# A change to a kernel

A Trainium2 kernel in raw Bass. Each change is traced through the code before it is run; then its result is given, and at the end why.

## The inputs

The reference program's inputs, by name, type and shape:

~~~text
x: float32 [16, 512, 512]
ctx_768: float32 [16, 120, 384]
g_xattn: float32 [1]
g_ffn: float32 [1]
L0_xattn_Wq: float32 [512, 512]
L0_xattn_bq: float32 [512]
L0_xattn_Wk: float32 [384, 512]
L0_xattn_bk: float32 [512]
L0_xattn_Wv: float32 [384, 512]
L0_xattn_bv: float32 [512]
L0_xattn_Wo: float32 [512, 512]
L0_xattn_bo: float32 [512]
L0_ffn_weight_q: int8 [512, 512]
L0_ffn_weight_scale: float32 [512]
L0_ffn_bias: float32 [512]
~~~

## The kernel

This version passes the check below. Parts that the changes do not touch are left out, as marked.

~~~python
from contextlib import ExitStack
import numpy as np
import concourse.bass as bass
from concourse import mybir
ALU = mybir.AluOpType
ACT = mybir.ActivationFunctionType
AX = mybir.AxisListType
F32 = mybir.dt.float32
F32R = mybir.dt.float32r
BF16 = mybir.dt.bfloat16
I8 = mybir.dt.int8
I32 = mybir.dt.int32
P = 128
HEADS = 16
DH = 32
ROWG = P // DH
BANK = 512
# ... lines 18 to 21 left out
def nth(n, per, k=0):
    return n * per + k + 1
def gated_layer(nc, x, x_t, ctx_t, consts_f32, consts_bf16, consts_pick, g_xattn, g_ffn, wq, bq, wk, bk, wv, bv, wo, bo,
                wq8, w_scale, w_bias, out):
    B, S, D = x.shape
    PAIRS, _, CT, KEYS2 = ctx_t.shape
    KEYS = KEYS2 // 2
    QT = S // P
    DT = D // P
    SCALE = float(DH) ** -0.5
    assert S == BANK and D == BANK and QT == 4 and DT == 4 and HEADS == DT * ROWG and B == 2 * PAIRS and B >= 4
    x_v = x.rearrange("b (t p) d -> b t p d", t=QT)
    out_v = out.rearrange("b (t p) d -> b t p d", t=QT)
    rstd_rows = nc.dram_tensor("rstd_rows", (2, S), F32).ap()
    rstd_v = rstd_rows.rearrange("h (p t) -> h p t", t=QT)
    q_rows = nc.dram_tensor("q_rows", (DT, 2, P, S), F32).ap()
    k_rows = nc.dram_tensor("k_rows", (2, 2, DT, P, KEYS2), F32).ap()
    with ExitStack() as ctx:
# ... lines 40 to 43 left out
        def sem(name):
            return ctx.enter_context(nc.semaphore(name))
        ident_r = sb("ident_r", [P, P], F32R)
        ident_b = sb("ident_b", [P, P], BF16)
        ones_f = sb("ones_f", [P, DH])
# ... lines 49 to 51 left out
        wk_hi, wk_lo = sb("wk_hi", [P, CT, D], F32R), sb("wk_lo", [P, CT, D], F32R)
        wv_hi, wv_lo = sb("wv_hi", [P, CT, D], F32R), sb("wv_lo", [P, CT, D], F32R)
# ... lines 54 to 61 left out
        rstd_b = sb("rstd_b", [P, S])
        xt = sb("xt", [P, DT, S])
        xt_hi, xt_lo = sb("xt_hi", [P, DT, S], F32R), sb("xt_lo", [P, DT, S], F32R)
        ctx_sb = sb("ctx_sb", [P, CT, KEYS2])
        ctx_hi, ctx_lo = sb("ctx_hi", [P, CT, KEYS2], F32R), sb("ctx_lo", [P, CT, KEYS2], F32R)
        q_sb = [sb(f"q_sb{i}", [P, S]) for i in range(2)]
        q_parts, k_parts = sb("q_parts", [P, 2, S], F32R), sb("k_parts", [P, 2, KEYS2], F32R)
        q_stack = [sb(f"q_stack{i}", [P, ROWG, S], F32R) for i in range(2)]
        k_stack = sb("k_stack", [P, HEADS, KEYS], F32R)
        k_sb = [sb(f"k_sb{i}", [P, DT, KEYS2]) for i in range(2)]
        v_sb = [sb(f"v_sb{i}", [P, D]) for i in range(3)]
        row_max = sb("row_max", [P, QT * ROWG, DT])
        max_sp = sb("max_sp", [P, QT, P], F32R)
        probs = sb("probs", [P, ROWG, S])
        inv_sum = sb("inv_sum", [P, S])
        on = sb("on", [P, S])
        with nc.sbuf_tensor("u_tail", [P, CT, D], F32) as u_tail:
            pass
        o_hi0, o_lo0 = sb("o_hi0", [P, DT - 1, S], F32R), sb("o_lo0", [P, DT - 1, S], F32R)
        with nc.sbuf_tensor("wk_stage", [P, CT, D], F32) as wk_stage:
            pass
        o_hi1, o_lo1 = sb("o_hi1", [P, DT - 1, S], F32R), sb("o_lo1", [P, DT - 1, S], F32R)
        o_hi_end, o_lo_end = sb("o_hi_end", [P, S], F32R), sb("o_lo_end", [P, S], F32R)
        o_hi = [[tile[:, c] for c in range(DT - 1)] + [o_hi_end[:]] for tile in (o_hi0, o_hi1)]
        o_lo = [[tile[:, c] for c in range(DT - 1)] + [o_lo_end[:]] for tile in (o_lo0, o_lo1)]
# ... lines 87 to 95 left out
        scores = ps("scores", [P, ROWG, BANK])
        pv_ps, sum_ps = ps("pv_ps", [P, BANK]), ps("sum_ps", [P, BANK])
        bank_a, bank_b = ps("bank_a", [P, BANK]), ps("bank_b", [P, BANK])
# ... lines 99 to 117 left out
        wk_hi_done, wk_lo_done = sem("wk_hi_done"), sem("wk_lo_done")
        wo_gated, wo_hi_done, wo_lo_done = sem("wo_gated"), sem("wo_hi_done"), sem("wo_lo_done")
        rows_ready, bias_folded = sem("rows_ready"), sem("bias_folded")
        x_stats, x_mean, x_pool = sem("x_stats"), sem("x_mean"), sem("x_pool")
        x_scaled, xt_hi_done, x_split = sem("x_scaled"), sem("xt_hi_done"), sem("x_split")
        ctx_hi_done, ctx_split = sem("ctx_hi_done"), sem("ctx_split")
# ... lines 124 to 130 stand in the diff
        a_done, max_done = sem("a_done"), sem("max_done")
        max_hi_done, max_split = sem("max_hi_done"), sem("max_split")
        max_turned, max_copied = sem("max_turned"), sem("max_copied")
        s_done, p_ready, pv_done = sem("s_done"), sem("p_ready"), sem("pv_done")
        sum_done = sem("sum_done")
# ... lines 136 to 152 left out
        wq_stage, wv_stage, wo_stage = probs, x1[1][:, 0:CT], x1[0]
# ... lines 154 to 157 left out
        MAX_HI, MAX_LO = slice(P - 2 * HEADS, P - HEADS), slice(P - HEADS, P)
        STRIPS = [slice(r * DH, (r + 1) * DH) for r in range(ROWG)]
        def is_batch(n):
            return 0 <= n < B
        def k_of(i):
            return i // 2 * 2 + 2
        def keys_of(n):
            return slice((n % 2) * KEYS, (n % 2 + 1) * KEYS)
        def key_tiles(n):
# ... lines 167 to 172 stand in the diff
            tile = o_lo0[:, j] if j < DT - 1 else o_lo_end[:]
            return tile[:, 0:2 * KEYS2].rearrange("p (h k) -> p h k", h=2)
        def x1_of(n):
            return x1[n % 2]
        def flat(tile):
# ... lines 178 to 180 left out
        zt_own = flat(k_sb[1 - LAST // 2 % 2])[:, 0:D].bitcast(BF16)
# ... lines 182 to 184 left out
        u_last = [u_tail[:, c] for c in range(CT)] + [rstd_b[:]]
        @block.sync
        def _(sp):
            def load(landed, dst, src):
                sp.dma_start(dst, src).then_inc(landed, 16)
            def rows(w):
                return w.rearrange("(c p) n -> p c n", p=P)
            def load_x(n, t):
                if n == 1 and t >= 2:
                    load(x1st_landed[t - 2], cen[:, t - 2, 0:D], x_v[n, t])
                else:
                    sp.wait_ge(x_stats, nth(0, QT, t) if n == 1 else nth(n, QT, t) - 2)
                    load(x_landed[t % 2], x_in[:, t % 2], x_v[n, t])
            def load_xt(n):
                if n > 0:
                    sp.wait_ge(x_split, nth(n - 1, DT, 3))
                if n == 1:
                    sp.wait_ge(q_done, nth(0, DT, 0))
                load(xt_landed, xt[:], x_t[n])
            def store_rstd(n):
                sp.wait_ge(x_pool, nth(n, 2, 1))
                sp.dma_start(rstd_v[n % 2], ln_rstd[:]).then_inc(rstd_stored, 16)
            def load_rstd(n):
                sp.wait_ge(rstd_stored, 16 * (n - 1))
                sp.wait_ge(x_scaled, nth(n - 2, DT, 3))
                load(rstd_landed, rstd_b[:], rstd_rows[n % 2].partition_broadcast(P))
            def load_residual(n, t):
                if n > 1:
                    sp.wait_ge(out_stored[n % 2][t], 16 * (n // 2))
                if n == 0:
                    sp.wait_ge(wo_lo_done, 2)
                    sp.wait_ge(bv_ready, 1)
                load(r_landed[n % 2][t], x1_of(n)[:, t], x_v[n, t])
            def load_ctx(pair):
                if pair == 1:
                    sp.wait_ge(k_done, nth(0, DT, 3))
                if pair > 0:
                    sp.wait_ge(ctx_split, pair)
                load(ctx_landed, ctx_sb[:], ctx_t[pair])
            def store_q(n, j):
# ... lines 225 to 233 stand in the diff
                    load(q_stacked[j % 2], q_stack[j % 2][STRIPS[block]].bitcast(F32),
                         q_rows[j, part].rearrange("(r d) s -> d r s", d=DH))
            def store_k(pair, j):
                sp.wait_ge(k_split, nth(pair, DT, j))
                if pair > 1:
                    sp.wait_ge(k_stacked[j // 2], 48 * (2 * (pair - 1)))
                sp.dma_start(k_rows[pair % 2, :, j].rearrange("h p k -> p h k"),
                             k_parts_of(pair, j).bitcast(F32)).then_inc(k_stored[j // 2], 16)
            def stack_k(n, h):
                sp.wait_ge(k_stored[h], 16 * nth(n // 2, 2, 1))
                if n > 0:
                    sp.wait_ge(s_done, nth(n - 1, DT, 2 * h + 1))
                heads = slice(h * HEADS // 2, (h + 1) * HEADS // 2)
# ... lines 247 to 258 stand in the diff
            for c in range(DT):
                load(wq_landed[c], wq_stage[:, c], rows(wq)[:, c])
            load_ctx(0)
            load(wk_landed[0], wk_stage[:, :, 0:D // 2], rows(wk)[:, :, 0:D // 2])
            load(wk_landed[1], wk_stage[:, :, D // 2:D], rows(wk)[:, :, D // 2:D])
            load_xt(0)
            for t in range(QT):
                load(x0_landed[t], x0_stage[t], x_v[0, t])
            load(bk_landed, bk_c[:], bk)
            load(bq_landed, bq_c[:], bq)
            load(gates_landed, gates[:, 0:1], g_xattn.partition_broadcast(P))
            load(gates_landed, gates[:, 1:2], g_ffn.partition_broadcast(P))
            for t in range(QT):
                load_x(1, t)
            load(wv_landed, wv_stage, rows(wv))
            load(wo_landed, wo_stage[:], rows(wo))
            load(bv_landed, bv_c[:], bv)
            load_xt(1)
            sp.wait_ge(x_stats, nth(0, QT, 3))
            load(rest_landed, u_sb[:].bitcast(I32), rows(wq8))
            load(rest_landed, gbo_r[:], bo.partition_broadcast(P))
# ... lines 280 to 299 stand in the diff
            load_rstd(2)
# ... lines 301 to 353 stand in the diff
                if is_batch(f):
                    load_rstd(f)
                    load_xt(f)
            for i in range(0, B):
                step(i)
            for t in range(QT):
                store(B - 2, t)
            store(LAST, 0)
            for t in range(QT):
                sp.wait_ge(out_stored[0][t], 16 * (B // 2))
                sp.wait_ge(out_stored[1][t], 16 * (B // 2 - (t in ADDED_LAST)))
            sp.wait_ge(last_stored, 16 * len(ADDED_LAST))
        @block.tensor
        def _(pe):
# ... lines 368 to 375 left out
            def project_q(n, j, bank, chunks=range(DT)):
                cols = slice(j * P, (j + 1) * P)
# ... lines 378 to 392 left out
            def project_k_whole(j, bank):
                pe.wait_ge(ctx_landed, 16)
                pe.wait_ge(wk_landed[j // 2], 16)
                for c in range(CT):
                    ins = pe.matmul(bank[:, 0:KEYS2], wk_stage[:, c, j * P:(j + 1) * P], ctx_sb[:, c],
                                    start=c == 0, stop=c == CT - 1)
                ins.then_inc(k_done, 1)
            def project_k(pair, j, bank):
                cols, half = slice(j * P, (j + 1) * P), slice(j % 2 * KEYS2, (j % 2 + 1) * KEYS2)
                pe.wait_ge(ctx_split, pair + 1)
                for c in range(CT):
                    ins = three(bank[:, half], (wk_hi[:, c, cols], wk_lo[:, c, cols]), (ctx_hi[:, c], ctx_lo[:, c]),
                                c == 0, c == CT - 1)
                ins.then_inc(k_done, 1)
            def project_v(n, bank, chunks=range(CT)):
                pe.wait_ge(ctx_split, n // 2 + 1)
                for c in chunks:
                    ins = three(bank[0:KEYS, :], (ctx_hi[:, c, keys_of(n)], ctx_lo[:, c, keys_of(n)]),
                                (wv_hi[:, c], wv_lo[:, c]), c == 0, c == CT - 1)
                    if c == CT - 1:
                        ins.then_inc(v_done, 1)
            def scores_by_query(n, j):
                pe.wait_ge(q_ready, nth(n, DT, j))
                pe.wait_ge(k_ready, nth(n // 2, DT, j))
                for t in range(QT):
                    for r in range(ROWG):
                        ins = pe.matmul(scores[:, r, t * KEYS:(t + 1) * KEYS],
                                        q_of(n, j)[STRIPS[r], t * P:(t + 1) * P],
                                        k_sb[n // 2 % 2][STRIPS[r], j, keys_of(n)], start=True, stop=True)
                ins.then_inc(a_done, 1)
            def turn_max(n, bank):
                pe.wait_ge(max_split, nth(n, 1))
                for t in range(QT):
                    ins = pe.matmul(bank[:, t * P:(t + 1) * P], max_sp[:, t], ident_r[:], start=True, stop=True)
                ins.then_inc(max_turned, 1)
# ... lines 428 to 438 stand in the diff
                pe.wait_ge(p_ready, nth(i, DT, j))
                if i > 0 or j > 0:
                    pe.wait_ge(o_norm, nth(i, DT, j) - 1)
                for r in range(ROWG):
                    ins = pe.matmul(sum_ps[STRIPS[r], :], ones_f[0:KEYS, :], probs[0:KEYS, r], start=True, stop=True)
                ins.then_inc(sum_done, 1)
                for r in range(ROWG):
                    h = slice((j * ROWG + r) * DH, (j * ROWG + r + 1) * DH)
                    ins = pe.matmul(pv_ps[STRIPS[r], :], v_sb[i % 3][0:KEYS, h], probs[0:KEYS, r], start=True, stop=True)
                ins.then_inc(pv_done, 1)
            def add_heads(m, t, c, bank):
                toks = slice(t * P, (t + 1) * P)
# ... lines 451 to 485 left out
            def spread_rstd(n):
# ... lines 487 to 489 left out
                for t in range(QT):
                    ins = pe.transpose(sum_ps[:, t * P:(t + 1) * P], ln_rstd[:, t:t + 1].broadcast_to([P, P]), ident_r[:].bitcast(F32))
                ins.then_inc(rstd_spread, 1)
            def fold_bias(bank, chunks):
                pe.wait_ge(wo_gated, 1)
                pe.wait_ge(bv_landed, 16)
                for c in chunks:
                    ins = pe.matmul(bank[:], bv_c[:, c:c + 1].broadcast_to([P, P]), wo_stage[:, c],
# ... lines 498 to 500 left out
            def step(i):
# ... lines 502 to 593 left out
                turn_max(b, sum_ps)
# ... lines 595 to 605 left out
            def last_step():
# ... lines 607 to 645 left out
                turn_z(m, 1, sum_ps)
                project_o(i, 3, scores[:, 3])
            def turns_and_layers():
# ... lines 649 to 661 left out
                last_layer(1, sum_ps)
# ... lines 663 to 690 left out
            pe.wait_ge(wv_lo_done, CT)
# ... lines 692 to 695 left out
            project_v(0, bank_a, range(2, CT))
            project_v(1, bank_b, range(CT - 1))
            pe.wait_ge(wq_centred, DT)
            turn_max(0, pv_ps)
            project_v(1, bank_b, range(CT - 1, CT))
            pe.wait_ge(pick_ready, 1)
            pe.wait_ge(rstd_copied, 1)
            pe.wait_ge(wk_lo_done, CT)
# ... lines 704 to 710 left out
        def _(act):
            def load(landed, dst, src):
                act.dma_start(dst, src).then_inc(landed, 16)
            def high_x(n, c):
# ... lines 715 to 719 left out
                act.activation(xt_hi[:, c], xt[:, c], ACT.Copy).then_inc(xt_hi_done, 1)
            def high_wq(c):
                act.wait_ge(wq_centred, c + 1)
                act.activation(wq_hi[:, c], wq_stage[:, c], ACT.Copy).then_inc(wq_hi_done, 1)
            def high_ctx(pair):
                act.wait_ge(ctx_landed, 16 * (pair + 1))
                if pair > 0:
                    act.wait_ge(v_done, nth(2 * pair - 1, 1))
                act.activation(flat(ctx_hi), flat(ctx_sb), ACT.Copy).then_inc(ctx_hi_done, 1)
            def bias_k(pair, j, bank):
                half = 0 if pair == 0 else j % 2
                act.wait_ge(k_done, nth(pair, DT, j if pair == 0 else j // 2 * 2 + 1))
                act.activation(k_sb[pair % 2][:, j], bank[:, half * KEYS2:(half + 1) * KEYS2], ACT.Identity,
                               bias=bk_c[:, j:j + 1]).then_inc(k_ready, 1)
            def bias_q(n, j, bank):
                act.wait_ge(q_split, nth(n, DT, j) - 2)
                act.wait_ge(q_done, nth(n, DT, j))
                act.activation(q_of(n, j), bank[:], ACT.Identity, bias=bq_c[:, j:j + 1]).then_inc(q_ready, 1)
            def bias_q0(j):
                act.wait_ge(q0_scaled, j + 1)
# ... lines 740 to 748 stand in the diff
                    act.wait_ge(k_stored[(j - 1) // 2 % 2], 16 * (2 * pair + (j > 0) * (1 + (j == 2))))
                act.activation(k_parts_of(pair, j)[:, 0], k_sb[pair % 2][:, j], ACT.Copy).then_inc(k_hi_done, 1)
            def copy_v(n, bank):
                act.wait_ge(v_done, nth(n, 1))
                act.activation(v_sb[n % 3][0:KEYS], bank[0:KEYS], ACT.Copy).then_inc(v_ready, 1)
            def high_max(n):
                act.wait_ge(max_done, nth(n, DT, 3))
                act.activation(max_sp[:, :, MAX_HI], row_max[:].rearrange("p (t r) j -> p t (r j)", r=ROWG),
# ... lines 757 to 764 stand in the diff
                    act.wait_ge(pv_done, nth(i, DT, j) - 1)
                act.activation(probs[0:KEYS], scores[0:KEYS], ACT.Exp, scale=SCALE).then_inc(p_ready, 1)
            def log_sums(i, j):
                act.wait_ge(sum_done, nth(i, DT, j))
                if i > 0 or j > 0:
                    act.wait_ge(o_norm, nth(i, DT, j) - 1)
                act.activation(inv_sum[:], sum_ps[:], ACT.Ln).then_inc(log_done, 1)
# ... lines 772 to 774 left out
            def high_o(i, j):
# ... lines 776 to 780 left out
                act.activation(o_hi[i % 2][j], on[:], ACT.Copy).then_inc(o_hi_done, 1)
# ... lines 782 to 791 left out
            def integers(m, t):
# ... lines 793 to 795 left out
                act.activation(z_b[t % 2][:], cen[:, t % 2, 0:D], ACT.Copy, bias=-MAGIC).then_inc(z_ready, 1)
# ... lines 797 to 804 left out
            def integers_last(t):
                act.wait_ge(scaled, nth(LAST, QT, t))
                act.activation(z_last[t], cen_last[t], ACT.Copy, bias=-MAGIC).then_inc(z_ready, 1)
            def copy_zt_own(m, h, bank):
                act.wait_ge(z_turned, nth(m, 2, h))
                act.activation(zt_own, bank[:].bitcast(BF16), ACT.Copy).then_inc(zt_ready, 1)
            def copy_zt_last(t, bank):
                act.wait_ge(last_turned, t + 1)
                act.activation(zt_last[t], bank[:].bitcast(BF16)[:, 0:D], ACT.Copy).then_inc(last_zt, 1)
            def copy_zt(m, h, bank):
# ... lines 815 to 817 left out
                act.activation(zt[:].rearrange("p t c s -> p (t c s)"), bank[:].bitcast(BF16), ACT.Copy).then_inc(zt_ready, 1)
            def step(i):
                e, m, b, n = i - 2, i - 1, i + 1, i + 2
                keys_next = is_batch(n) and n % 2 == 0
                values_next = is_batch(n) and n % 2 == 1
                pair = n // 2
                exponentials(i, 0)
                if is_batch(e):
# ... lines 826 to 837 stand in the diff
                if values_next and i > 1:
                    copy_v(n - 1, bank_b)
                high_o(i, 0)
                if is_batch(e):
# ... lines 842 to 846 left out
                if is_batch(b):
                    bias_q(b, 1, bank_b)
                if i == 0:
                    act.wait_ge(wo_gated, 1)
# ... lines 851 to 876 stand in the diff
                if i == 0:
# ... lines 878 to 883 stand in the diff
                exponentials(i, 3)
                if is_batch(m):
                    centre(m, 2)
                if is_batch(b):
# ... lines 888 to 893 stand in the diff
                invert_sums(i, 3)
                if is_batch(n):
                    high_x(n, 1)
                if is_batch(b):
# ... lines 898 to 910 stand in the diff
                if values_next:
                    copy_v(n, bank_a)
                    if is_batch(n + 1):
                        high_ctx(pair + 1)
# ... lines 915 to 921 stand in the diff
                exponentials(i, 1)
                quant_round(e, 2)
                quant_round(e, 3)
                high_o(i, 0)
# ... lines 926 to 952 left out
            def turns_and_layers():
# ... lines 954 to 957 left out
                copy_zt_own(LAST - 1, 1, sum_ps)
# ... lines 959 to 973 left out
            load(ident_landed, ident_stage, consts_f32)
            load(picks_landed, picks[:], consts_pick)
            act.preload_act_table_set("natural_log_exp_and_others")
            act.wait_ge(ident_landed, 16)
            act.activation(ident_r[:], ident_stage, ACT.Copy).then_inc(ident_ready, 1)
# ... lines 979 to 983 left out
            for c in range(DT):
                bias_k(0, c, scores[:, c])
            high_ctx(0)
            for c in range(CT):
# ... lines 988 to 1001 stand in the diff
            act.activation(gates[:], gates[:], ACT.Tanh).then_inc(gates_ready, 1)
            act.preload_act_table_set("natural_log_exp_and_others")
            bias_q0(2)
            split_high(0, 1)
            bias_q0(3)
            act.wait_ge(rstd_spread, 2)
            act.activation(rstd_b[:].rearrange("q (p t) -> q t p", t=QT), sum_ps[:].rearrange("q (t p) -> q t p", t=QT),
                           ACT.Copy).then_inc(rstd_copied, 1)
            high_x(1, 0)
            copy_v(0, bank_a)
            high_max(0)
            high_x(1, 1)
            copy_max(0, pv_ps)
            high_x(1, 2)
            copy_v(1, bank_b)
            high_x(1, 3)
            split_high(0, 2)
# ... lines 1019 to 1024 left out
        def _(dve):
# ... lines 1026 to 1040 left out
            def scale_q0(j, bank):
                dve.wait_ge(rstd0_copied, 1)
                dve.wait_ge(q_done, nth(0, DT, j))
                dve.tensor_tensor(q_of(0, j), bank[:], rstd0[:], ALU.mult).then_inc(q0_scaled, 1)
            def centre_wq(c):
                dve.wait_ge(wq_mean, 1)
                dve.tensor_tensor(wq_stage[:, c], wq_stage[:, c], pv_ps[:], ALU.subtract).then_inc(wq_centred, 1)
# ... lines 1048 to 1055 left out
            def low_x(n, c):
                dve.wait_ge(xt_hi_done, nth(n, DT, c))
                dve.tensor_tensor(xt_lo[:, c], xt[:, c], xt_hi[:, c].bitcast(F32), ALU.subtract).then_inc(x_split, 1)
            def low_ctx(pair):
                dve.wait_ge(ctx_hi_done, pair + 1)
                dve.tensor_tensor(flat(ctx_lo), flat(ctx_sb), flat(ctx_hi).bitcast(F32), ALU.subtract).then_inc(ctx_split, 1)
            def maxima(n, j):
# ... lines 1063 to 1065 left out
                dve.tensor_reduce(row_max[:].rearrange("p (t r) j -> p r t j", r=ROWG)[:, :, :, j],
                                  scores[:, :, 0:QT * KEYS].rearrange("p r (t k) -> p r t k", t=QT),
                                  AX.X, ALU.max).then_inc(max_done, 1)
            def low_max(n):
                dve.wait_ge(max_hi_done, nth(n, 1))
                dve.tensor_tensor(max_sp[:, :, MAX_LO], row_max[:].rearrange("p (t r) j -> p t (r j)", r=ROWG),
                                  max_sp[:, :, MAX_HI].bitcast(F32), ALU.subtract).then_inc(max_split, 1)
            def split_low(n, j):
                dve.wait_ge(q_hi_done, nth(n, DT, j))
                dve.tensor_tensor(q_parts[:, 1], q_of(n, j), q_parts[:, 0].bitcast(F32), ALU.subtract).then_inc(q_split, 1)
            def split_low_k(pair, j):
                dve.wait_ge(k_hi_done, nth(pair, DT, j))
                parts = k_parts_of(pair, j)
                dve.tensor_tensor(parts[:, 1], k_sb[pair % 2][:, j], parts[:, 0].bitcast(F32),
                                  ALU.subtract).then_inc(k_split, 1)
# ... lines 1081 to 1100 left out
            def quant_factors(m, h):
                two = slice(2 * h, 2 * h + 2)
# ... lines 1103 to 1107 left out
                dve.reciprocal(q_rec[:, two], q_unit[:, two]).then_inc(q_steps, 1)
            def low_o_last():
                dve.wait_ge(o_hi_done, nth(LAST, DT, DT - 1))
                dve.tensor_tensor(o_lo[LAST % 2][DT - 1], on[:], o_hi[LAST % 2][DT - 1].bitcast(F32),
                                  ALU.subtract).then_inc(o_last_split, 1)
# ... lines 1113 to 1116 left out
            def quant_factors_last(t):
                one = slice(t, t + 1)
# ... lines 1119 to 1145 left out
            def step(i):
# ... lines 1147 to 1149 left out
                if i > 0 and is_batch(f):
                    x_statistics(f, 0)
                if keys_next and i > 0:
                    low_ctx(pair)
                if is_batch(e):
# ... lines 1155 to 1178 stand in the diff
                    x_statistics(3, 0)
                    x_statistics(3, 1)
                if is_batch(e):
                    dequantise(e, 2, bank_a)
# ... lines 1183 to 1199 stand in the diff
                    dequantise(e, 3, bank_b)
                if i == 0:
                    x_statistics(3, 2)
                    gate_rows()
                if is_batch(m):
                    residual(m, 2, bank_a)
                if is_batch(m):
# ... lines 1207 to 1217 stand in the diff
                if is_batch(b):
                    low_max(b)
                normalise_o(i, 3)
                if i == 0:
                    fold_rows(bank_b)
                if is_batch(n):
                    low_x(n, 0)
                if is_batch(m):
                    residual(m, 3, bank_b)
                if is_batch(n):
                    low_x(n, 1)
                    low_x(n, 2)
# ... lines 1230 to 1237 stand in the diff
                    dve.tensor_copy(flat(w8_b), w8_stage).then_inc(rows_ready, 1)
# ... lines 1239 to 1245 stand in the diff
                normalise_o(i, 0)
                residual(m, 0, bank_b)
                x1_statistics(m, 0)
                residual(m, 1, bank_a)
                x1_statistics(m, 1)
# ... lines 1251 to 1266 left out
            def turns_and_layers():
# ... lines 1268 to 1289 left out
                dequantise_own(LAST, 1, sum_ps)
# ... lines 1291 to 1301 left out
            dve.tensor_scalar(k_stack[STRIPS[3]], picks[STRIPS[3]].unsqueeze(2).broadcast_to([DH, HEADS, KEYS]), -1.0, None,
# ... lines 1303 to 1309 left out
            x_statistics(1, 0)
            scale_q0(0, bank_a)
            x_statistics(1, 1)
            scale_q0(1, bank_b)
            low_ctx(0)
# ... lines 1315 to 1330 stand in the diff
            low_x(1, 3)
# ... lines 1332 to 1338 stand in the diff
            for i in range(0, LAST):
                step(i)
            last_step()
            turns_and_layers()
        @block.gpsimd
        def _(pool):
# ... lines 1345 to 1353 left out
            def scale_x(n, c):
                if n > 1:
                    pool.wait_ge(rstd_landed, 16 * (n - 1))
                else:
                    pool.wait_ge(rstd_copied, 1)
                pool.wait_ge(xt_landed, 16 * (n + 1))
# ... lines 1360 to 1365 stand in the diff
                pool.tensor_scalar(x1_var[:, two], x1_mv[:, two, 1], LN_EPS, 1.0, ALU.add, ALU.mult).then_inc(x1_pool, 1)
                pool.wait_ge(x1_pool, nth(m, 8, 4 * h))
                pool.tensor_tensor(x1_rstd[:, two], x1_var[:, two], half_neg[:, two], ALU.pow).then_inc(x1_pool, 1)
                pool.wait_ge(x1_pool, nth(m, 8, 4 * h + 1))
                pool.tensor_tensor(x1_std[:, two], x1_var[:, two], x1_rstd[:, two], ALU.mult).then_inc(x1_pool, 1)
# ... lines 1371 to 1373 left out
                pool.tensor_scalar(cen[:, :, D], x1_std[:, two], Q_EPS, 1.0, ALU.mult, ALU.mult).then_inc(x1_pool, 1)
            def deviation_last(t):
                one = slice(t, t + 1)
# ... lines 1377 to 1380 left out
            def quant_units(m, h):
                two = slice(2 * h, 2 * h + 2)
                pool.wait_ge(amax_done, nth(m, QT, 2 * h + 1))
                pool.tensor_tensor(q_xs[:, two], q_amax[:, two], x1_rstd[:, two], ALU.mult).then_inc(xs_ready, 1)
# ... lines 1385 to 1387 left out
            def low_o(i, j):
                pool.wait_ge(o_hi_done, nth(i, DT, j))
                pool.tensor_tensor(o_lo[i % 2][j], on[:], o_hi[i % 2][j].bitcast(F32), ALU.subtract).then_inc(o_split, 1)
            def low_wo(c):
                pool.wait_ge(wo_hi_done, 1)
                pool.tensor_tensor(wo_lo[:, c], wo_stage[:, c], wo_hi[:, c].bitcast(F32), ALU.subtract).then_inc(wo_lo_done, 1)
# ... lines 1394 to 1404 left out
            def step(i):
# ... lines 1406 to 1410 left out
                if i == 0:
                    x_rstds(2)
                    low_wo(slice(0, 1))
# ... lines 1414 to 1416 left out
                if i == 0:
                    low_wo(slice(1, DT))
# ... lines 1419 to 1494 left out
            for c in range(DT):
                pool.wait_ge(wq_hi_done, c + 1)
                pool.tensor_tensor(wq_lo[:, c], wq_stage[:, c], wq_hi[:, c].bitcast(F32), ALU.subtract).then_inc(wq_lo_done, 1)
            x_rstds(0)
            for c in range(CT):
                pool.wait_ge(wk_hi_done, c + 1)
                pool.tensor_tensor(wk_lo[:, c], wk_stage[:, c], wk_hi[:, c].bitcast(F32), ALU.subtract).then_inc(wk_lo_done, 1)
# ... lines 1502 to 1510 stand in the diff
            turns_and_layers()
def kernel(x, ctx_768, g_xattn, g_ffn, L0_xattn_Wq, L0_xattn_bq, L0_xattn_Wk, L0_xattn_bk, L0_xattn_Wv, L0_xattn_bv,
           L0_xattn_Wo, L0_xattn_bo, L0_ffn_weight_q, L0_ffn_weight_scale, L0_ffn_bias):
    import ml_dtypes
    import concourse.bacc as bacc
# ... lines 1516 to 1519 left out
    B, KEYS, DC = ctx_768.shape
    DT = x.shape[2] // P
# ... lines 1522 to 1525 left out
    arrays = dict(
        x=c(x), x_t=x_t, ctx_t=ctx_t, consts_f32=np.eye(P, dtype=np.float32), consts_bf16=np.eye(P, dtype=ml_dtypes.bfloat16),
        consts_pick=c(np.tile(np.eye(P // 8).reshape(ROWG, DT, ROWG, DT).transpose(0, 1, 3, 2).reshape(P // 8, P // 8), (8, 1)).astype(np.float32)),
# ... lines 1529 to 1539 left out
~~~

## The check

Each version is built for the chip and then run in the instruction-level simulator with its race detector on. The run must end, and the outputs must be finite and agree with the reference within bounds. A version can fail by a data race, a semaphore race, a deadlock, NaN or inf, wrong values, a read of memory that it has not written, or a refusal by the build. The simulator fills memory that was never written with NaN and refuses most reads of bytes that still belong to an earlier tile. The race detector takes semaphore waits and drains, with what follows from them, as order. Queue order serves between TensorE's matmuls and transposes, except in the row-tile case below; on another engine it does not order a compute instruction's write after an earlier compute instruction's read, whatever the distance. It also counts as data races, when nothing orders them, two engines on one PSUM bank and 32-partition quadrant, reads included; two matmuls from different row tiles of one tiling mode into one bank and quadrant; and two Pool instructions in which different Q7 cores both read or both write the same 16 partitions, the cores being counted from each operand's start partition. A wait on an engine's compute instruction covers its earlier compute instructions. Most reads of SBUF or PSUM bytes last written under another tensor's name are refused, padding included.

## Change 1, to the kernel above

~~~diff
--- before.py
+++ after.py
@@ -124,7 +124,7 @@
         k_done, k_ready = sem("k_done"), sem("k_ready")
         q_done, q_ready = sem("q_done"), sem("q_ready")
         q_hi_done, q_split, k_hi_done, k_split = sem("q_hi_done"), sem("q_split"), sem("k_hi_done"), sem("k_split")
-        q_stored, q_stacked = sem("q_stored"), [sem(f"q_stacked{i}") for i in range(2)]
+        q_stored, q_stacked = [sem(f"q_stored{j}") for j in range(DT)], [sem(f"q_stacked{i}") for i in range(2)]
         k_stored, k_stacked = [sem(f"k_stored{h}") for h in range(2)], [sem(f"k_stacked{h}") for h in range(2)]
         max_spread = sem("max_spread")
         v_done, v_ready = sem("v_done"), sem("v_ready")
@@ -167,6 +167,10 @@
             return n // 2, 2 * (n % 2), 2 * (n % 2) + 1
         def q_of(n, j):
             return u_tail[:, j - 1] if n == 0 and j >= 2 else q_sb[j % 2][:]
+        def q_parts_of(n, j):
+            if n > 0 or j >= 2:
+                return q_parts[:]
+            return (o_lo1 if j == 0 else o_hi1)[:, 0:2]
         def k_parts_of(pair, j):
             if pair > 0:
                 return k_parts[:]
@@ -225,9 +229,9 @@
                 sp.wait_ge(q_split, nth(n, DT, j))
                 if n > 0:
                     sp.wait_ge(q_stacked[j % 2], 48 * nth(n - 1, 2, j // 2))
-                sp.dma_start(q_rows[j].rearrange("h p s -> p h s"), q_parts[:].bitcast(F32)).then_inc(q_stored, 16)
+                sp.dma_start(q_rows[j].rearrange("h p s -> p h s"), q_parts_of(n, j).bitcast(F32)).then_inc(q_stored[j], 16)
             def stack_q(n, j):
-                sp.wait_ge(q_stored, 16 * nth(n, DT, j))
+                sp.wait_ge(q_stored[j], 16 * (n + 1))
                 if n > 0 or j >= 2:
                     sp.wait_ge(s_done, nth(n, DT, j) - 2)
                 for block, part in enumerate((0, 1, 0)):
@@ -247,12 +251,6 @@
                 for block, part in enumerate((0, 0, 1)):
                     rows_of = k_rows[n // 2 % 2, part, 2 * h:2 * h + 2].rearrange("j (r d) k -> d (j r) k", d=DH)
                     load(k_stacked[h], k_stack[STRIPS[block], heads].bitcast(F32), rows_of[:, :, keys_of(n)])
-            def spread_max(n):
-                sp.wait_ge(max_copied, nth(n, 1))
-                if n > 0:
-                    sp.wait_ge(s_done, nth(n - 1, DT, 3))
-                top = q_stack[0][STRIPS[3], 0:1].bitcast(F32)
-                load(max_spread, q_stack[1][STRIPS[3]].bitcast(F32), top.broadcast_to([DH, ROWG, S]))
             def store(n, t):
                 sp.wait_ge(out_ready, nth(n, QT, t))
                 sp.dma_start(out_v[n, t], x1_of(n)[:, t]).then_inc(out_stored[n % 2][t], 16)
@@ -280,20 +278,23 @@
             load(rest_landed, gws_r[:], w_scale.partition_broadcast(P))
             load(rest_landed, gbias_r[:], w_bias.partition_broadcast(P))
             load(rest_landed, ident_b[:], consts_bf16)
-            for j in range(DT):
-                store_k(0, j)
+            load_ctx(1)
+            load_x(2, 0)
+            store_k(0, 0)
+            store_k(0, 1)
             store_q(0, 0)
+            load_x(2, 1)
             stack_k(0, 0)
+            store_q(0, 1)
+            stack_q(0, 0)
+            store_k(0, 2)
+            store_k(0, 3)
+            stack_q(0, 1)
             stack_k(0, 1)
-            stack_q(0, 0)
-            load_x(2, 0)
-            load_x(2, 1)
-            load_ctx(1)
-            store_q(0, 1)
-            stack_q(0, 1)
             store_q(0, 2)
             load_x(2, 2)
             load_x(2, 3)
+            store_q(0, 3)
             load_x(3, 0)
             load_x(3, 1)
             store_rstd(2)
@@ -301,53 +302,53 @@
             load_xt(2)
             def step(i):
                 e, b, n, f = i - 2, i + 1, i + 2, i + 3
-                spread_max(i)
+                stack_q(i, 2)
                 if is_batch(e):
                     store(e, 0)
                 if is_batch(f):
                     load_x(f, 2)
-                if i > 0:
-                    store_q(i, 2)
-                stack_q(i, 2)
-                if is_batch(e):
-                    store(e, 1)
+                if is_batch(b):
+                    store_q(b, 0)
                 if i > 0:
                     load_residual(i, 0)
-                store_q(i, 3)
+                stack_q(i, 3)
+                if is_batch(b):
+                    stack_k(b, 0)
+                if is_batch(e):
+                    store(e, 1)
                 if is_batch(f):
                     load_x(f, 3)
+                if is_batch(b):
+                    store_q(b, 1)
                 if i > 0:
                     load_residual(i, 1)
                 if is_batch(b):
-                    stack_k(b, 0)
-                stack_q(i, 3)
+                    stack_q(b, 0)
                 if is_batch(k_of(i)):
                     store_k(k_of(i) // 2, 2 * (i % 2))
                 if is_batch(e):
                     store(e, 2)
-                if is_batch(b):
-                    store_q(b, 0)
                 if is_batch(f + 1):
                     load_x(f + 1, 0)
+                if is_batch(b):
+                    store_q(b, 2)
+                if is_batch(b):
+                    stack_q(b, 1)
                 if is_batch(k_of(i)):
                     store_k(k_of(i) // 2, 2 * (i % 2) + 1)
-                if is_batch(b):
-                    stack_q(b, 0)
                 if is_batch(e):
                     store(e, 3)
-                if is_batch(b):
-                    stack_k(b, 1)
-                    store_q(b, 1)
                 if i == 0:
                     load_residual(i, 0)
                     load_residual(i, 1)
                 load_residual(i, 2)
+                if is_batch(b):
+                    store_q(b, 3)
+                    stack_k(b, 1)
                 if is_batch(f):
                     store_rstd(f)
                 if is_batch(f + 1):
                     load_x(f + 1, 1)
-                if is_batch(b):
-                    stack_q(b, 1)
                 load_residual(i, 3)
                 if is_batch(n) and n % 2 == 0 and n // 2 + 1 < PAIRS:
                     load_ctx(n // 2 + 1)
@@ -428,11 +429,11 @@
             def scores_by_key(i, j):
                 pe.wait_ge(q_stacked[j % 2], 48 * nth(i, 2, j // 2))
                 pe.wait_ge(k_stacked[j // 2], 48 * nth(i, 1))
-                if j == 0:
-                    pe.wait_ge(max_copied, nth(i, 1))
                 if j == 1:
-                    pe.wait_ge(max_spread, 16 * nth(i, 1))
+                    pe.wait_ge(max_spread, nth(i, 1))
                 for r in range(ROWG):
+                    if j == 0 and r % 2 == 0:
+                        pe.wait_ge(max_copied, nth(i, 2, r // 2))
                     ins = pe.matmul(scores[0:KEYS, r], k_stack[:, j * ROWG + r], q_stack[j % 2][:, r], start=True, stop=True)
                 ins.then_inc(s_done, 1)
             def attend(i, j):
@@ -740,9 +741,11 @@
                 act.activation(q_of(0, j), q_of(0, j), ACT.Identity, bias=bq_c[:, j:j + 1]).then_inc(q_ready, 1)
             def split_high(n, j):
                 act.wait_ge(q_ready, nth(n, DT, j))
-                if n > 0 or j > 0:
-                    act.wait_ge(q_stored, 16 * (nth(n, DT, j) - 1))
-                act.activation(q_parts[:, 0], q_of(n, j), ACT.Copy).then_inc(q_hi_done, 1)
+                if n == 0 and j == 1:
+                    act.wait_ge(wk_lo_done, CT)
+                if n > 0 or j == 3:
+                    act.wait_ge(q_stored[(j - 1) % DT], 16 * (n + (j > 0)))
+                act.activation(q_parts_of(n, j)[:, 0], q_of(n, j), ACT.Copy).then_inc(q_hi_done, 1)
             def split_high_k(pair, j):
                 act.wait_ge(k_ready, nth(pair, DT, j))
                 if pair > 0:
@@ -757,8 +760,12 @@
                                ACT.Copy).then_inc(max_hi_done, 1)
             def copy_max(n, bank):
                 act.wait_ge(max_turned, nth(n, 1))
-                act.activation(q_stack[0][STRIPS[3]], bank[STRIPS[3]].unsqueeze(1).broadcast_to([DH, ROWG, S]),
-                               ACT.Copy).then_inc(max_copied, 1)
+                for two in (slice(0, 2), slice(2, 4)):
+                    act.activation(q_stack[0][STRIPS[3], two], bank[STRIPS[3]].unsqueeze(1).broadcast_to([DH, 2, S]),
+                                   ACT.Copy).then_inc(max_copied, 1)
+            def spread_max(n):
+                act.wait_ge(max_copied, nth(n, 2, 1))
+                act.activation(q_stack[1][STRIPS[3]], q_stack[0][STRIPS[3]], ACT.Copy).then_inc(max_spread, 1)
             def exponentials(i, j):
                 act.wait_ge(s_done, nth(i, DT, j))
                 if i > 0 or j > 0:
@@ -826,12 +833,16 @@
                     centre(e, 3)
                 if is_batch(b):
                     bias_q(b, 0, bank_b)
+                if i == 0:
+                    split_high(0, 3)
+                if is_batch(b):
+                    split_high(b, 0)
                 log_sums(i, 0)
                 invert_sums(i, 0)
+                spread_max(i)
                 if is_batch(e):
                     quant_round(e, 2)
                     quant_round(e, 3)
-                split_high(i, 3)
                 if keys_next:
                     bias_k(pair, 0, bank_b)
                     bias_k(pair, 1, bank_b)
@@ -851,26 +862,23 @@
                     act.activation(flat(wo_hi), flat(wo_stage), ACT.Copy).then_inc(wo_hi_done, 1)
                 if is_batch(e):
                     copy_zt(e, 1, bank_a)
+                if is_batch(b):
+                    split_high(b, 1)
                 log_sums(i, 1)
                 invert_sums(i, 1)
-                if is_batch(b):
-                    split_high(b, 0)
+                if i == 0:
+                    copy_v(2, bank_a)
                 if is_batch(k_of(i)):
                     split_high_k(k_of(i) // 2, 2 * (i % 2))
-                if i == 0:
-                    copy_v(2, bank_a)
                 high_o(i, 1)
                 exponentials(i, 2)
                 if is_batch(m):
                     centre(m, 1)
                 if is_batch(b):
                     bias_q(b, 2, bank_a)
+                    split_high(b, 2)
                 log_sums(i, 2)
                 invert_sums(i, 2)
-                if is_batch(b):
-                    split_high(b, 1)
-                if is_batch(k_of(i)):
-                    split_high_k(k_of(i) // 2, 2 * (i % 2) + 1)
                 if is_batch(m):
                     quant_round(m, 0)
                     quant_round(m, 1)
@@ -878,6 +886,8 @@
                     bias_k(pair, 2, bank_a)
                     bias_k(pair, 3, bank_a)
                 high_o(i, 2)
+                if is_batch(k_of(i)):
+                    split_high_k(k_of(i) // 2, 2 * (i % 2) + 1)
                 if is_batch(m):
                     integers(m, 0)
                     integers(m, 1)
@@ -888,6 +898,8 @@
                     bias_q(b, 3, bank_b)
                 if is_batch(m):
                     copy_zt(m, 0, bank_a)
+                if is_batch(b):
+                    split_high(b, 3)
                 if is_batch(n):
                     high_x(n, 0)
                 log_sums(i, 3)
@@ -898,13 +910,11 @@
                     high_max(b)
                 if is_batch(n):
                     high_x(n, 2)
+                if is_batch(b):
+                    copy_max(b, sum_ps)
                 high_o(i, 3)
-                if is_batch(b):
-                    copy_max(b, sum_ps)
                 if is_batch(n):
                     high_x(n, 3)
-                if is_batch(b):
-                    split_high(b, 2)
                 if keys_next and i > 0:
                     bias_k(pair, 2, bank_a)
                     bias_k(pair, 3, bank_a)
@@ -915,7 +925,7 @@
             def last_step():
                 i, m, e = LAST, LAST - 1, LAST - 2
                 exponentials(i, 0)
-                split_high(i, 3)
+                spread_max(i)
                 centre(e, 3)
                 log_sums(i, 0)
                 invert_sums(i, 0)
@@ -988,14 +998,16 @@
                 act.activation(wk_hi[:, c], wk_stage[:, c], ACT.Copy).then_inc(wk_hi_done, 1)
             act.wait_ge(rstd_spread, 1)
             act.activation(rstd0[:], sum_ps[:], ACT.Copy).then_inc(rstd0_copied, 1)
+            split_high_k(0, 0)
+            split_high_k(0, 1)
             act.wait_ge(bq_landed, 16)
             bias_q0(0)
+            split_high_k(0, 2)
+            split_high_k(0, 3)
             act.wait_ge(wv_landed, 16)
             act.activation(wv_hi[:, 0], wv_stage[:, 0], ACT.Copy).then_inc(wv_hi_done, 1)
             bias_q0(1)
             split_high(0, 0)
-            for j in range(DT):
-                split_high_k(0, j)
             for c in range(1, CT):
                 act.activation(wv_hi[:, c], wv_stage[:, c], ACT.Copy).then_inc(wv_hi_done, 1)
             act.wait_ge(gates_landed, 32)
@@ -1155,24 +1167,24 @@
                     quant_max(e, 2)
                     quant_max(e, 3)
                     quant_factors(e, 1)
+                if is_batch(b):
+                    split_low(b, 0)
                 if is_batch(e):
                     dequantise(e, 1, bank_a if is_batch(n) else bank_b)
                 if is_batch(b):
                     maxima(b, 0)
                 normalise_o(i, 0)
                 if i == 0:
-                    split_low(i, 3)
                     x_statistics(2, 2)
                     x_statistics(2, 3)
                 if is_batch(m):
                     residual(m, 0, bank_a)
                 if is_batch(m):
                     x1_statistics(m, 0)
-                if i > 0:
-                    split_low(i, 3)
                 if i > 0 and is_batch(f):
                     x_statistics(f, 1)
                 if is_batch(b):
+                    split_low(b, 1)
                     maxima(b, 1)
                 normalise_o(i, 1)
                 if i == 0:
@@ -1183,17 +1195,16 @@
                 if is_batch(m):
                     residual(m, 1, bank_b)
                     x1_statistics(m, 1)
+                if is_batch(k_of(i)):
+                    split_low_k(k_of(i) // 2, 2 * (i % 2))
                 if i > 0 and is_batch(f):
                     x_statistics(f, 2)
-                if is_batch(b):
-                    split_low(b, 0)
-                if is_batch(k_of(i)):
-                    split_low_k(k_of(i) // 2, 2 * (i % 2))
                 if is_batch(m):
                     quant_max(m, 0)
                     quant_max(m, 1)
                     quant_factors(m, 0)
                 if is_batch(b):
+                    split_low(b, 2)
                     maxima(b, 2)
                 normalise_o(i, 2)
                 if is_batch(e):
@@ -1207,11 +1218,10 @@
                     x1_statistics(m, 2)
                 if is_batch(f):
                     x_statistics(f, 3)
-                if is_batch(b):
-                    split_low(b, 1)
                 if is_batch(k_of(i)):
                     split_low_k(k_of(i) // 2, 2 * (i % 2) + 1)
                 if is_batch(b):
+                    split_low(b, 3)
                     maxima(b, 3)
                 if is_batch(m):
                     dequantise(m, 0, bank_a)
@@ -1230,8 +1240,6 @@
                     low_x(n, 3)
                 if is_batch(m):
                     x1_statistics(m, 3)
-                if is_batch(b):
-                    split_low(b, 2)
                 if i == LAST - 1:
                     dequantise(m, 1, bank_a)
                 if i == 0:
@@ -1239,7 +1247,6 @@
                     dve.wait_ge(rows_ready, 1)
             def last_step():
                 i, m, e = LAST, LAST - 1, LAST - 2
-                split_low(i, 3)
                 quant_max(e, 2)
                 quant_max(e, 3)
                 quant_factors(e, 1)
@@ -1315,16 +1322,14 @@
             maxima(0, 0)
             x_statistics(1, 2)
             scale_q0(2, bank_a)
-            split_low(0, 0)
-            for j in range(DT):
-                split_low_k(0, j)
             maxima(0, 1)
             x_statistics(1, 3)
             scale_q0(3, bank_b)
             maxima(0, 2)
+            split_low_k(0, 2)
+            split_low_k(0, 3)
             maxima(0, 3)
             low_max(0)
-            split_low(0, 1)
             low_x(1, 0)
             low_x(1, 1)
             low_x(1, 2)
@@ -1332,7 +1337,6 @@
             low_ctx(1)
             x_statistics(2, 0)
             x_statistics(2, 1)
-            split_low(0, 2)
             dve.wait_ge(gates_ready, 1)
             dve.wait_ge(wo_landed, 16)
             dve.tensor_scalar(flat(wo_stage), flat(wo_stage), gates[:, 0:1], None, ALU.mult).then_inc(wo_gated, 1)
@@ -1360,6 +1364,14 @@
                 by_tile = xt[:, c].rearrange("q (t p) -> q t p", t=QT)
                 pool.tensor_tensor(by_tile, by_tile, rstd_b[:].rearrange("q (p t) -> q t p", t=QT),
                                    ALU.mult).then_inc(x_scaled, 1)
+            def low_q0(j):
+                pool.wait_ge(q_hi_done, nth(0, DT, j))
+                parts = q_parts_of(0, j)
+                pool.tensor_tensor(parts[:, 1], q_of(0, j), parts[:, 0].bitcast(F32), ALU.subtract).then_inc(q_split, 1)
+            def low_k0(j):
+                pool.wait_ge(k_hi_done, nth(0, DT, j))
+                parts = k_parts_of(0, j)
+                pool.tensor_tensor(parts[:, 1], k_sb[0][:, j], parts[:, 0].bitcast(F32), ALU.subtract).then_inc(k_split, 1)
             def x1_deviations(m, h):
                 two = slice(2 * h, 2 * h + 2)
                 pool.wait_ge(x1_mean, nth(m, QT, 2 * h + 1))
@@ -1502,9 +1514,15 @@
             for c in range(CT):
                 pool.wait_ge(wv_hi_done, c + 1)
                 pool.tensor_tensor(wv_lo[:, c], wv_stage[:, c], wv_hi[:, c].bitcast(F32), ALU.subtract).then_inc(wv_lo_done, 1)
+            low_k0(0)
+            low_k0(1)
+            low_q0(0)
             x_rstds(1)
+            low_q0(1)
             for c in range(DT):
                 scale_x(1, c)
+            low_q0(2)
+            low_q0(3)
             for i in range(0, LAST):
                 step(i)
             last_step()
~~~

### Trace

1. Hunks in order.
 - `q_stored` becomes four semaphores, one per `j`.
 - `q_parts_of` puts batch 0's parts for j=0 in `o_lo1[:, 0:2]` and for j=1 in `o_hi1[:, 0:2]`.
 - `store_q`/`stack_q` use the new names; SP's `spread_max` DMA goes.
 - The SP preamble and step are reordered, with `load_ctx(1)` early and `store_q(0, 3)` before step 0.
 - PE waits on `max_copied` twice per batch and on `max_spread` with step 1.
 - ACT `split_high` has new waits, `copy_max` runs in two halves, `spread_max` is an ACT copy, and the high splits move.
 - DVE loses `split_low(0, *)` and `split_low_k(0, 0..1)`, and keeps `split_low_k(0, 2)` and `(0, 3)` after `maxima(0, 2)`.
 - Pool gains `low_q0(0..3)`, `low_k0(0)` and `low_k0(1)`.

2. Bytes of the new places. `flat(wo_hi), flat(wo_stage)` with `wo_stage = x1[0]` gives x1 four chunks. `wv_stage = x1[1][:, 0:CT]` then limits CT to 4, while `u_tail[:, 2]` needs at least 3. `u_last` has CT+1 entries for four tiles, which points to CT=3. `wk_stage` is then 3*2048 = 6144 B, exactly `o_hi1`; `o_lo1` lies beyond it. Does ACT's write of `o_hi1[:, 0]` in `split_high(0, 1)` meet Pool's last read of `wk_stage`? `if n == 0 and j == 1: act.wait_ge(wk_lo_done, CT)` closes it, and ACT's own earlier read too, since Pool waited on `wk_hi_done`. j=0 uses memory without a stage in it. Both halves are written under the `o_*1` names before the DMA reads them.

3. Reuse of `q_parts`. Batch 0 j=2 is its first use. j=3 waits `q_stored[2] >= 16`. n=1 j=0 waits `q_stored[3] >= 16*(1+0)`, and n=1 j=1 waits `q_stored[0] >= 32`. For the last batch n=B-1, j=3 waits `q_stored[2] >= 16*B`. Each names the immediately preceding store. Each store waits on the low split, so both halves are complete.

4. Shared `q_split`. Pool gives 1 to 4, DVE 5 onwards. Can DVE's fifth come early? `split_low(1, 0)` waits `q_hi_done >= 5`; that activation follows `q_stored[3] >= 16`; `store_q(0, 3)` waited `q_split >= 4`. All four Pool increments precede it. `bias_q(1, 0)` waits 5-2=3 and `bias_q(1, 1)` waits 4, which also frees `u_tail` before `high_o(0, 1)` and `high_o(0, 2)` overwrite it. These hold.

5. The `q_stacked` counts with more than one transfer in flight. `store_q(1, 2)` waits `q_stacked[0] >= 96` after `stack_q(1, 0)` was issued. Could the third group of 48 fill it? `stack_q(1, 0)` waits `s_done >= 3`, and `scores_by_key(0, 2)` waited 96 itself. For j=3, `stack_q(1, 1)` waits `s_done >= 4`. The warning in the Trainium skill's DMA page about two DMAs sharing one semaphore therefore does not bite here.

6. Max rows. `copy_max(n)` raises `max_copied` to 2n+1 and 2n+2; PE waits `nth(i, 2, r // 2)`, the same values. `spread_max(n)` waits 2n+2, so the same-engine read after write is covered. Next `copy_max` overwrites `q_stack[0]`, which `spread_max` read: PE waited `max_spread`, and ACT waited `s_done` for j=1, so it is ordered. All operands start at partition 96 and lie in SBUF or are PSUM reads by ACT, which is legal. Whether PE issues `attend(i, 0)` before `scores_by_key(i, 1)` decides whether `spread_max` behind `log_sums(i, 0)` can hang; those PE lines are left out.

7. SP blocking in the preamble. `store_q(0, 3)` needs `low_q0(3)`, which needs ACT's `split_high(0, 3)` in step 0, after `exponentials(0, 0)` and `bias_q(1, 0)`. The stacks for score 0 are issued earlier and batch 1's x is loaded. Pool's `scale_x(1, *)` comes before `low_q0(2)`. No printed line there needs SP beyond this point. `load_ctx(1)` waits `k_done >= 4` and `ctx_split >= 1`, which covers the readers of `ctx_sb`. `load_x(2, 0)` waits `x_stats >= 7`, given by `x_statistics(1, 2)`.

8. Shared `k_split`. Pool: `low_k0(0)` and `low_k0(1)` increment it, after all of `wv_lo`. DVE: `split_low_k(0, 2)` and `(0, 3)` increment it. SP: `store_k(0, 0)` waits 1, `store_k(0, 1)` waits 2. Can DVE's increment meet these?
 - DVE's wait is `k_hi_done >= 3`, ACT's third high split. ACT before it: `split_high_k(0, 0)`, `(0, 1)`, `bias_q0(0)`. None waits for Pool's low halves.
 - The `maxima(0, 2)` before it needs `q_ready >= 3` through PE. ACT before `bias_q0(2)` waits wv, gates and `q0_scaled`, none of them `k_split`.
 - PE's printed wait is `wv_lo_done >= CT`; those Pool instructions precede `low_k0(0)`, so that wait says nothing about it.
 - `spread_rstd(1)` would depend on `x_rstds(1)`, behind both Pool splits. Its place against `scores_by_query(0, 2)` is left out; ACT takes its result only after `bias_q0(3)`.

9. Consequence of step 8. Without such an order, DVE's first increment may arrive while `low_k0(0)` is pending. `k_split >= 1` then passes and the DMA can read `o_lo0[:, 0]` with its low half missing. The wait is met by different increments, unlike in q's case, where step 4 found a chain. Later pairs use DVE only, and start behind `k_stored`.

10. Remaining Pool neighbours. All added operands start at partition 0, so the Q7 cores keep their own partitions. `low_o(0, j)` overwrites `o_lo0[:, j]` only after scores that needed `k_stacked[j // 2]`, hence the store. That closes.

11. Weighing. The `q_parts` and `q_split` moves are well closed. The split of `k_split` between Pool and DVE has no ordering line in print, and only the hidden place of `spread_rstd(1)` could supply one. The forecast is a semaphore race at `store_k(0, 0)`, with real doubt from the omitted PE lines.

Verdict before the run: it fails with a semaphore race (chance of passing: 40 in 100).

### Result

The version failed with a semaphore race.

~~~text
SemaphoreRace: DVE (I-8975) increments semaphore 180:k_split from 2 to 3 and is not ordered after SP (I-92)'s wait for it >= 1, which can be met by Pool (I-11060) (incremented it to 1) and also by this update: on hardware the wait may pass after either.
~~~

## Trying a fix

Steps 8 and 9 found this: DVE's 2-to-3 increment of `k_split` is `split_low_k(0, 2)`, SP's wait for 1 is `store_k(0, 0)`, Pool's is `low_k0(0)`. DVE's first increment must follow both of Pool's; one wait before it also protects `store_k(0, 1)` and needs no new semaphore.

~~~diff
--- before.py
+++ after.py
@@ -1327,4 +1327,5 @@
             scale_q0(3, bank_b)
             maxima(0, 2)
+            dve.wait_ge(k_split, 2)
             split_low_k(0, 2)
             split_low_k(0, 3)
~~~

DVE's increments to 3 and 4 now follow the two Pool increments that SP's waits for 1 and 2 count. The wait should not hang: `maxima(0, 2)` needs `bias_q0(2)`, which ACT issues after every high half of `wv`, and Pool then reaches `low_k0(1)` without this DVE point. `q_split` already has its chain. The main risk is a second fault in left-out PE lines, such as the order around `max_spread` or a PSUM bank. Chance of passing: 77 in 100.

The patched version deadlocked.

~~~text
DeadlockException: Deadlock detected!
simulate(): machine quiescent with 9 timeline(s) still parked — deadlock:
  Core 0: DVE waits for ACT, ACT waits for SP, SP waits for DVE.
  Core 0: DVE is stuck at I-9022 (TensorTensor, kernel.py:1087): q_hi_done (Sem177) is 5 and must be >= 6. ACT I-6792 (Activation, kernel.py:748) would add 1, but ACT is stuck at it; 58 more instructions would add to it.
  Core 0: ACT is stuck at I-6792 (Activation, kernel.py:748): q_stored0 (Sem181) is 16 and must be >= 32. SP I-149 (DMACopy, kernel.py:232) would add 16, but comes 2 instructions after I-146, where SP is stuck; 14 more instructions would add to it.
  Core 0: SP is stuck at I-146 (DMACopy, kernel.py:193): x_stats (Sem165) is 12 and must be >= 13. DVE I-9030 (BNStats, kernel.py:1048) would add 1, but comes 4 instructions after I-9022, where DVE is stuck; 51 more instructions would add to it.
[cut]
~~~

### A second try, on top of the first

The message shows no `k_split` race; the run has passed DVE's new wait and stops in a deadlock behind it, cut after three engines. DVE, in `split_low(1, 1)`, needs `q_hi_done` 6. ACT's `split_high(1, 1)` would give it, but waits for `q_stored[0]` at 32, which `store_q(1, 0)` brings. SP is two instructions short of that store, in `load_x(3, 2)`, whose wait is `nth(3, QT, 2) - 2` = 13. The thirteenth `x_stats` is `x_statistics(3, 0)`, which step 0 on DVE places behind `split_low(1, 1)`. The change put `load_x(f, 2)` ahead of `store_q(b, 0)` while making ACT need that store earlier. The store must come first. In later steps `x_statistics(f, 0)` opens DVE's step, so exchanging the two blocks suits every step.

~~~diff
--- before.py
+++ after.py
@@ -306,8 +306,8 @@
                 if is_batch(e):
                     store(e, 0)
+                if is_batch(b):
+                    store_q(b, 0)
                 if is_batch(f):
                     load_x(f, 2)
-                if is_batch(b):
-                    store_q(b, 0)
                 if i > 0:
                     load_residual(i, 0)
~~~

`store_q(1, 0)` needs `q_split` 5 and `q_stacked[0]` 48, both already reachable, so ACT, DVE and then `x_statistics(3, 0)` proceed. `load_x(3, 3)` wants 14, which DVE gives before `split_low(1, 2)`; `load_x(4, 0)` wants 15 and follows `store_q(1, 1)`, so neither closes a like cycle. No count changes. The risk left is a later race or deadlock in this reordered program that the early stop hid, chiefly around left-out PE lines. Chance of passing: 72 in 100.

The patched version passed the check.

The run confirms both patches together. The first alone deadlocked, the second was not run alone, and the patched version was not run on a chip. The wait cures the `k_split` race. It gives up an overlap: `split_low_k(0, 2)` and `maxima(0, 3)` now stand behind Pool's `low_k0(1)`. "DVE's first increment must follow both of Pool's" is too strong: separate semaphores for Pool and DVE would serve. The exchange removes the deadlock and keeps the change's early split. The second try's "The change put `load_x(f, 2)` ahead of `store_q(b, 0)`" is wrong: the load stood ahead of that store before the change too, and what is new is that the split comes earlier.

## Why change 1 failed

The rule for the race: an increment that a wait did not count is safe when ordered after the wait or after the increments that the wait counted. The report therefore means that DVE's increment had neither order. Before the change DVE made every `k_split` increment, in its own order.

The rule for the deadlock: an in-order queue must not put a wait ahead of an instruction on which that wait's own producer depends. Before the change `split_low(b, 1)` stood on DVE after `normalise_o(i, 2)`, so `x_statistics(3, 0)` came first and SP could take `load_x(f, 2)` before `store_q(b, 0)`. The change moved both halves of the split up, ACT's ahead of `log_sums(i, 1)` and DVE's to `maxima(b, 1)`, and left SP's two blocks in their old order.

A chip could be harmed by the race (not run). If DVE increments first, the store can send `o_lo0[:, 0]` before Pool has written its low half. The report rules out a left-out line that orders DVE after Pool's increment.

The trace in hindsight. Step 8 decided the race by listing both incrementers and finding no printed way back from DVE's wait to Pool's low halves. Step 9 drew the consequence.

The result also closes the doubt of steps 8 and 11. Had the left-out place of `spread_rstd(1)` ordered DVE after Pool's increments, there would have been no race.

The deadlock was outside the trace. Step 7 followed SP only as far as `store_q(0, 3)`, and step 3 checked that `split_high(1, 1)` names the right store, not whether SP can reach it. Taking SP's step 0 line by line against DVE's would have shown the cycle.

Step 4's chain for `q_split` is borne out: the patched version still shares that semaphore between Pool and DVE, and passes. The hang that step 6 left open, with `spread_max` behind `log_sums(i, 0)`, did not occur in the passing run.

To carry over. When part of a semaphore's increments moves to another engine, check for every wait meant for one engine's increments that the other's first increment is ordered after that wait or after the increments it counts. When a split moves earlier, check also that no queue holds the store it needs behind a wait whose producer itself depends on that split, by its place in an engine's queue or by a wait.
